# A change to a kernel

A Trainium2 kernel in raw Bass. Each change is traced through the code before it is run; then its result is given, and at the end why.

## The inputs

The reference program's inputs, by name, type and shape:

~~~text
x: float32 [128, 128, 384]
adj: float32 [128, 128, 128]
L0_gnn_Wl: float32 [2, 384, 384]
L0_gnn_bl: float32 [2, 384]
L0_gnn_Ws: float32 [2, 384, 384]
L0_gnn_bs: float32 [2, 384]
L0_gnn_Wr: float32 [2, 384, 384]
L0_gnn_br: float32 [2, 384]
L0_gnn_ln_w: float32 [2, 384]
L0_gnn_ln_b: float32 [2, 384]
L0_ffn_enc_w: float32 [384, 64]
L0_ffn_enc_b: float32 [64]
L0_ffn_sw_w: float32 [64, 8]
L0_ffn_sw_b: float32 [8]
L0_ffn_w1: float32 [8, 384, 64]
L0_ffn_b1: float32 [8, 64]
L0_ffn_w2: float32 [8, 64, 384]
L0_ffn_b2: float32 [8, 384]
~~~

## The kernel

This version passes the check below. Parts that the changes do not touch are left out, as marked.

~~~python
from contextlib import ExitStack
import numpy as np
import concourse.bass as bass
from concourse import mybir
F32 = mybir.dt.float32
F32R = mybir.dt.float32r
I32 = mybir.dt.int32
U32 = mybir.dt.uint32
ALU = mybir.AluOpType
ACT = mybir.ActivationFunctionType
AX_X = mybir.AxisListType.X
P = 128
LN_INPUT_EPS = 1e-5
LN_LAYER_EPS = 1e-12
DENOM_EPS = 1e-10
ADJS = 4
BODY = 8
HIGH, LOW = 64, 96
def build(nc, x, adj, Wl, bl, Ws, bs, Wr, br, ln_w, ln_b,
          enc_w, enc_b, sw_w, sw_b, w1, b1, w2, b2, out):
    B, S, D = x.shape
    L = Wl.shape[0]
    C = D // P
    E, _, R = w1.shape
    TOKENS = B * S
    T = 2
    TILE = T * P
    TILES = TOKENS // TILE + E
    CAP = TOKENS + TILE
    TAIL = E * CAP
    WORDS = D + 4
    SCALE, SHIFT, PROB, ID = D, D + 1, D + 2, D + 3
    BATCH = 4
    RING = 8
    TILES_OF = TOKENS // TILE
    assert S == P and D == C * P and C == 3 and L == 2 and 2 * R == P and B % RING == 0 and CAP % P == 0
    assert TILES % RING == 0 and TILES >= 2 * RING and E <= P
    ctx = ExitStack()
    with ctx:
        def sb(name, shape, dt=F32, where=ctx):
            return where.enter_context(nc.sbuf_tensor(name, shape, dt))
        def sem(name):
            return ctx.enter_context(nc.semaphore(name))
        def per_layer(name):
            return [sem(f"{name}{l}") for l in range(L)]
        buckets = nc.dram_tensor("buckets", [TAIL + TILE, WORDS], F32, kind="Internal").ap()
        bank = [ctx.enter_context(nc.psum_tensor(f"bank{k}", [P, 512], F32)) for k in range(8)]
        ident = sb("ident", [P, P])
# ... lines 49 to 52 left out
        b1_col = sb("b1_col", [P, E])
        tile_row = sb("tile_row", [1, TILES], I32)
        tile_expert = sb("tile_expert", [1, TILES], I32)
        const_in, ffn_in = sem("const_in"), sem("ffn_in")
        wt_in = [sem(f"wt_in{l}") for l in range(L)]
        zeroed, ident_made, ident_r_made = sem("zeroed"), sem("ident_made"), sem("ident_r_made")
        filled, route_consts_made = sem("filled"), sem("route_consts_made")
# ... lines 60 to 65 left out
        scattered = [sem(f"scattered{k}") for k in range(RING)]
        pads_made, pads_stored = sem("pads_made"), sem("pads_stored")
        ids_made, pads_cleared, row_consts = sem("ids_made"), sem("pads_cleared"), sem("row_consts")
        ends_done, ends_ready, tiles_ready = sem("ends_done"), sem("ends_ready"), sem("tiles_ready")
        gnn_ctx = ExitStack()
        with gnn_ctx:
            wT_hi = sb("wT_hi", [P, L, 3, C, D], F32R, gnn_ctx)
# ... lines 73 to 76 left out
            def ring_sb(n, name, shape, dt=F32):
                return [sb(f"{name}{k}", shape, dt, gnn_ctx) for k in range(n)]
# ... lines 79 to 107 left out
            pads = sb("pads", [P, T, WORDS], F32, gnn_ctx)
# ... lines 109 to 120 left out
            ones = sb("ones", [P, P], F32, gnn_ctx)
            earlier = sb("earlier", [P, P], F32, gnn_ctx)
# ... lines 123 to 134 left out
            counts = ring_sb(2, "counts", [P, BATCH + 1, E])
            w2_spare_top = ring_sb(2, "w2_spare_top", [P, D], F32R)
            w2_spare_bottom = ring_sb(2, "w2_spare_bottom", [P, D], F32R)
            one_row = {}
            for name, shape in (("ends", [1, E]), ("bases", [1, E]), ("held", [1, E]), ("starts", [1, E, TILES_OF]),
                                ("filled_tiles", [1, E, TILES_OF]), ("tiles_of", [1, E]), ("lower", [1, E, E]),
                                ("lower_tiles", [1, E, E]), ("tiles_upto", [1, E]), ("skip", [1, E]),
                                ("numbers", [1, TILES, E]), ("behind", [1, TILES, E]), ("skipped", [1, TILES, E]),
                                ("expert", [1, TILES]), ("row", [1, TILES]), ("rows_before", [1, TILES])):
                one_row[name] = sb(name, shape, F32, gnn_ctx)
            end_words = sb("end_words", [1, E], I32, gnn_ctx)
            x_loaded = [sem(f"x_loaded{k}") for k in range(2)]
            xres_loaded = sem("xres_loaded")
            adj_loaded = [sem(f"adj_loaded{k}") for k in range(ADJS)]
# ... lines 149 to 155 left out
                "carried", "first_added", "second_added", "third_added", "counts_ready"))
            places_done, placed_done, dest_done, ids_done, ids_moved, dest_ready = map(sem, (
                "places_done", "placed_done", "dest_done", "ids_done", "ids_moved", "dest_ready"))
            table = sem("table")
            bias_loaded = sem("bias_loaded")
            ln1_bn_done, ln1_stats_done = sem("ln1_bn_done"), sem("ln1_stats_done")
            ln1_eps_added, ln1_rstd_done, ln1_scale_ready = sem("ln1_eps_added"), sem("ln1_rstd_done"), sem("ln1_scale_ready")
# ... lines 163 to 182 left out
            SCORES, EXPO, TURNED = slice(0, P), slice(P, 2 * P), slice(0, P)
            TURNED_X1, TURNED_X1_LAST = slice(2 * P, 4 * P), slice(3 * P, 4 * P)
            logits_of = score_bank[:, 2 * P:2 * P + BATCH * E]
            places_of = score_bank[:, 2 * P + BATCH * E:2 * P + 2 * BATCH * E]
            ends_of = score_bank[:, 2 * P + 2 * BATCH * E:2 * P + 2 * BATCH * E + E]
            route_parts = setup_bank[:, C * P:C * P + (C + 1) * E]
            weight_banks = (bank[4], bank[5], bank[6])
            LAG = 2
            UNITS = L * B
            LOOP = 4 * RING
            FIRST, LAST = LAG + 1 + 3 * RING, B - 2 - ADJS
            assert (LAST + 1 - FIRST) % LOOP == 0 and RING % ADJS == 0 and FIRST % 2 == 1
            TURN_LAG, LOGIT_LAG, CHOICE_LAG, PLACE_LAG, SCATTER_LAG = LAG + 2, LAG + 3, LAG + 4, LAG + 5, LAG + 6
# ... lines 196 to 224 left out
            def later(n):
                return not isinstance(n, int) or n > 0
            def steps(eng, step):
                for i in range(0, FIRST):
                    step(i, i)
                with eng.Fori(0, (LAST + 1 - FIRST) // LOOP) as some:
                    for k in range(LOOP):
                        step(some * LOOP + (FIRST + k), FIRST + k)
                for i in range(LAST + 1, B + SCATTER_LAG):
                    step(i, i)
# ... lines 235 to 248 left out
                return min(UNITS, UNITS - (B + LAG - i)) if isinstance(i, int) and i >= B else 0
            def after(s, batches):
                return not isinstance(s, int) or s >= batches * BATCH
            W_STEP, W_COPIES = 2, 4
            assert W_STEP + 2 * E + 1 <= FIRST
            def w2_turn(i, half):
                n = 2 * (i - W_STEP) + half if isinstance(i, int) else -1
                return divmod(n, W_COPIES) if 0 <= n < W_COPIES * E else None
# ... lines 257 to 259 left out
            CONST_LOADS, BIAS_LOADS, FFN_LOADS = 8, 3, C + 5
            with nc.Block() as block:
                @block.sync
                def _(sp):
# ... lines 264 to 275 left out
                    def step(i, key):
                        if known(i + 3, 0, key + 3):
                            load_x(i + 3, (key + 3) % 2)
                        if known(i + 1, 0, key + 1):
                            load_adj(i + 1, (key + 1) % ADJS)
                        if known(i - LAG, 1, key):
                            load_residual(i - LAG)
# ... lines 283 to 296 left out
                    load_x(2, 0)
                    def first_steps(i, key):
                        step(i, key)
                        if isinstance(i, int) and i == 0:
                            sp.wait_ge(wT_done, 3 * L * C)
                            raw_top, raw_bottom = w2_top[:].bitcast(F32), w2_bottom[:].bitcast(F32)
                            by_row = w2.rearrange("e r d -> r e d")
# ... lines 304 to 311 left out
                                sp.dma_start(raw_bottom[row:row + 1, :, :], b2.rearrange("(o e) d -> o e d", o=1)
                                             ).then_inc(ffn_in, 16)
                    steps(sp, first_steps)
                    sp.wait_ge(pads_made, 1)
                    sp.dma_start(buckets[TAIL:TAIL + TILE, :].rearrange("(p t) w -> p t w", t=T), pads[:]
                                 ).then_inc(pads_stored, 16)
                    sp.wait_ge(ends_ready, 1)
                    for e in range(E):
                        row = sp.value_load(end_words[0:1, e:e + 1], min_val=e * CAP, max_val=e * CAP + TOKENS)
                        sp.dma_start(buckets[bass.ds(row, TILE), :].rearrange("(p t) w -> p t w", t=T), pads[:]
                                     ).then_inc(pads_stored, 16)
                @block.tensor
                def _(pe):
                    def turn_h(v, n):
# ... lines 326 to 454 left out
                    def step(i, key):
                        for half, u, _, v, t in slots(i, key):
                            n = passed(i)
                            if u:
                                n, odd = number(u, half)
                                project_left(u, n, odd)
                                project_right(u, n, odd)
                            turning = half == 1 and sample(i, key, TURN_LAG)
                            routed = half == 0 and sample(i, key, LOGIT_LAG)
                            counted = half == 1 and batch_end(i, key, PLACE_LAG)
                            if routed:
                                logits(*routed, n, u)
                            if counted:
                                places(*counted, n, u)
                            if turning:
                                turn_x1_first(*turning, n)
                            if u:
                                turn_delta(n)
                            if t:
                                turn_h(t, n + 2)
                            if turning:
                                turn_x1_last(*turning, n + 2 if t else UNITS)
                            if v:
                                scores(n + 1)
                                project_self(v, n + 1, 1 - odd)
                            if u:
                                aggregate(n, odd)
                            if u and isinstance(i, int) and i == 0:
                                make_router()
# ... lines 484 to 494 left out
                    pe.wait_ge(placed_done, B)
                    pe.matmul(ends_of, ones[:], counts[(B // BATCH - 1) % 2][:, BATCH, :], start=True, stop=True
                              ).then_inc(ends_done, 1)
                @block.scalar
                def _(act):
                    def exponentials(n, odd):
                        act.wait_ge(negmax_ready, n + 1)
                        act.activation(score_bank[:, EXPO], score_bank[:, SCORES], ACT.Exp, bias=neg_max[odd][:, 0:1],
                                       scale=float(D) ** -0.5, accum_out=exp_sum[odd][:, 0:1]).then_inc(exp_done, 1)
                    def seed_left(u, n):
                        if later(n):
# ... lines 506 to 589 left out
                    def step(i, key):
                        for half, u, _, v, t in slots(i, key):
                            n = passed(i)
                            finished = half == 1 and sample(i, key, LAG + 1)
                            turned_over = half == 0 and sample(i, key, LOGIT_LAG)
                            compared = half == 0 and batch_end(i, key, CHOICE_LAG)
                            if u:
                                n, odd = number(u, half)
                                exponentials(n, odd)
                                seed_left(u, n)
                                seed_right(u, n)
                                if half == (0 if isinstance(i, int) and i < LAG else 1) and known(i + 2, 0, key + 2):
                                    normalise_x(i + 2, key % 2)
                            if turned_over:
                                copy_x1T(turned_over[0], n)
                            if u:
                                self_term(n, odd)
                            if v:
                                seed_self(v, n + 1)
                            if w2_turn(i, half):
                                split_w2(*w2_turn(i, half))
                            if u:
                                high_left(n)
                            if finished:
                                relu(finished[0])
                            if u:
                                high_right(n)
                                high_deltaT(n)
                            if t:
                                copy_hT(n + 2, odd, t[1])
                            if compared:
                                route_odds(compared[0])
# ... lines 622 to 636 left out
                def _(dve):
# ... lines 638 to 813 left out
                                              w2_spare_bottom[e % 2][LOW:P, :].bitcast(F32), ALU.subtract
                                              ).then_inc(w2_low_made, 1)
                    def tile_table():
                        o = one_row
                        dve.wait_ge(ends_done, 1)
                        dve.tensor_copy(end_words[:], ends_of[0:1, :]).then_inc(ends_ready, 1)
                        dve.wait_ge(route_consts_made, 1)
                        dve.tensor_tensor(o["held"][:], ends_of[0:1, :], o["bases"][:], ALU.subtract).then_inc(table, 1)
                        dve.wait_ge(table, 1)
                        dve.tensor_tensor(o["filled_tiles"][:], o["starts"][:],
                                          o["held"][:].unsqueeze(2).broadcast_to([1, E, TILES_OF]), ALU.is_lt
                                          ).then_inc(table, 1)
                        dve.wait_ge(table, 2)
                        dve.tensor_reduce(o["tiles_of"][:], o["filled_tiles"][:], AX_X, ALU.add).then_inc(table, 1)
                        dve.wait_ge(table, 3)
                        dve.tensor_tensor(o["lower_tiles"][:], o["lower"][:],
                                          o["tiles_of"][:].unsqueeze(1).broadcast_to([1, E, E]), ALU.mult
                                          ).then_inc(table, 1)
                        dve.tensor_scalar(o["skip"][:], o["tiles_of"][:], -float(TILE), float(CAP), ALU.mult, ALU.add
                                          ).then_inc(table, 1)
                        dve.wait_ge(table, 5)
                        dve.tensor_reduce(o["tiles_upto"][:], o["lower_tiles"][:], AX_X, ALU.add).then_inc(table, 1)
                        dve.wait_ge(table, 6)
                        dve.tensor_tensor(o["behind"][:], o["numbers"][:],
                                          o["tiles_upto"][:].unsqueeze(1).broadcast_to([1, TILES, E]), ALU.is_ge
                                          ).then_inc(table, 1)
                        dve.wait_ge(table, 7)
                        dve.tensor_reduce(o["expert"][:], o["behind"][:], AX_X, ALU.add).then_inc(table, 1)
                        dve.tensor_tensor(o["skipped"][:], o["behind"][:],
                                          o["skip"][:].unsqueeze(1).broadcast_to([1, TILES, E]), ALU.mult
                                          ).then_inc(table, 1)
                        dve.wait_ge(table, 9)
                        dve.tensor_scalar(tile_expert[:], o["expert"][:], float(E - 1), None, ALU.min).then_inc(table, 1)
                        dve.tensor_reduce(o["rows_before"][:], o["skipped"][:], AX_X, ALU.add).then_inc(table, 1)
                        dve.wait_ge(table, 11)
                        dve.scalar_tensor_tensor(o["row"][:], o["numbers"][:, :, 0], float(TILE), o["rows_before"][:],
                                                 ALU.mult, ALU.add).then_inc(table, 1)
                        dve.wait_ge(table, 12)
                        dve.tensor_scalar(tile_row[:], o["row"][:], float(TAIL), None, ALU.min).then_inc(tiles_ready, 1)
                    def constants():
                        dve.memset(w2_bottom[R:P, :, :].bitcast(F32), 0.0).then_inc(w2_cleared, 1)
                        dve.memset(pads[:], 0.0).then_inc(pads_cleared, 1)
                        dve.memset(ones[:], 1.0).then_inc(filled, 1)
                        for e in range(E):
                            dve.memset(counts[1][:, BATCH, e:e + 1], float(e * (CAP // P))).then_inc(filled, 1)
                        dve.wait_ge(ident_made, 1)
                        dve.tensor_copy(ident_r[:], ident[:]).then_inc(ident_r_made, 1)
                    def centre_encoder():
                        turned_enc = setup_bank[0:R, 0:C * P]
# ... lines 863 to 955 left out
                def _(pool):
# ... lines 957 to 1051 left out
                    def step(i, key):
                        for half, u, w, _, t in slots(i, key):
                            if half == 0 and isinstance(i, int) and i < LAG:
                                x_scale(i + 2)
                            if w:
                                layer_scale(*number(w, 1 - half))
                            if u:
                                n, odd = number(u, half)
                                square_denominator(n, odd)
                            measured = half == 1 and sample(i, key, TURN_LAG)
                            chosen = half == 0 and batch_end(i, key, PLACE_LAG)
                            if chosen:
                                count(*chosen)
                            for s, k, slot in leaving(i, key, half):
                                scatter(s, slot)
                            if u:
                                cut_high(n)
                                cut_low(n)
                            if half == 0 and known(i + 2, 0, key + 2) and not (isinstance(i, int) and i < LAG):
                                x_scale(i + 2)
                            if measured:
                                x1_scale(*measured)
                            if t:
                                split_hT(n + 2, odd)
# ... lines 1076 to 1092 left out
                    pool.wait_ge(pads_cleared, 1)
                    pool.iota(pads[:].bitcast(I32)[:, :, ID], pattern=[[1, T]], base=TOKENS, channel_multiplier=T
                              ).then_inc(pads_made, 1)
                    for name, pattern in (("starts", [[0, E], [TILE, TILES_OF]]), ("numbers", [[1, TILES], [0, E]]),
                                          ("bases", [[CAP, E]]), ("lower", [[1, E], [-1, E]])):
                        pool.iota(one_row[name][:], pattern=pattern, base=0, channel_multiplier=0,
                                  allow_small_or_imprecise_dtypes=True).then_inc(row_consts, 1)
                    pool.wait_ge(row_consts, 4)
                    pool.nop(nofuse=True)
                    pool.tensor_scalar(one_row["lower"][:], one_row["lower"][:], 0.0, None, ALU.is_ge
                                       ).then_inc(route_consts_made, 1)
                    steps(pool, step)
        ffn_ctx = ExitStack()
        with ffn_ctx:
            def ring_sb(n, name, shape, dt=F32):
                return [sb(f"{name}{k}", shape, dt, ffn_ctx) for k in range(n)]
            OUT_RING = 4
            tok = ring_sb(RING, "tok", [P, T, WORDS])
# ... lines 1111 to 1115 left out
            gelu_top = ring_sb(4, "gelu_top", [P, TILE], F32R)
            gelu_bottom = ring_sb(4, "gelu_bottom", [P, TILE], F32R)
            out_rows = ring_sb(OUT_RING, "out_rows", [P, T, D])
            tok_loaded = [sem(f"tok_loaded{k}") for k in range(RING)]
            stored = [sem(f"stored{k}") for k in range(OUT_RING)]
            ones_cleared, ones_set = sem("ones_cleared"), sem("ones_set")
            n2_act_ready, n2_dve_ready, turned, first_copied, last_copied = map(sem, (
                "n2_act_ready", "n2_dve_ready", "turned", "first_copied", "last_copied"))
            w1_picked, b1_picked, hidden_done, gelu_ready, gelu_top_ready, gelu_bottom_ready = map(sem, (
# ... lines 1125 to 1129 left out
            OUTPUT, GELUS, DEPTH = 4, 4, 5
            def tiles(eng, step):
                for i in range(RING):
                    step(i, i)
                with eng.Fori(1, TILES // RING) as block_of:
                    for k in range(RING):
                        step(block_of * RING + k, k)
                for i in range(TILES, TILES + DEPTH):
                    step(i, i % RING)
            def there(j):
                return not isinstance(j, int) or 0 <= j < TILES
            def past(j, n):
                return not isinstance(j, int) or j >= n
            with nc.Block() as block:
                @block.sync
                def _(sp):
                    def load(j, k):
                        if past(j, RING):
                            sp.wait_ge(stored[k % OUT_RING], 16 * T // OUT_RING * (j - RING - k % OUT_RING) + 16 * T)
                        row = sp.value_load(tile_row[0:1, j:j + 1] if isinstance(j, int) else
                                            tile_row[0:1, bass.ds(j, 1)], min_val=0, max_val=TAIL)
                        sp.dma_start(tok[k][:], buckets[bass.ds(row, TILE), :].rearrange("(p t) w -> p t w", t=T)
                                     ).then_inc(tok_loaded[k], 16)
                    for k in range(RING):
                        sp.wait_ge(scattered[k], 16 * (B // RING))
                    sp.wait_ge(pads_stored, 16 * (E + 1))
                    sp.wait_ge(tiles_ready, 1)
                    for j in range(RING):
                        load(j, j)
                    with sp.Fori(1, TILES // RING) as block_of:
                        for k in range(RING):
                            load(block_of * RING + k, k)
                    for k in range(OUT_RING):
                        sp.wait_ge(stored[k], 16 * T * (TILES // OUT_RING))
                @block.tensor
                def _(pe):
                    def turn(j, k):
                        pe.wait_ge(n2_act_ready, j + 1)
                        pe.wait_ge(n2_dve_ready, j + 1)
                        if past(j, 2):
                            pe.wait_ge(first_copied, j - 1)
                            pe.wait_ge(last_copied, j - 1)
                        first, last_bank = turn_banks[k % 2]
                        for c in range(C):
                            o = first[:, c * TILE:(c + 1) * TILE] if c < 2 else last_bank[:, 0:TILE]
                            for t in range(T):
                                last = pe.transpose(o[:, t * P:(t + 1) * P],
                                                    n2_rows[k % 2][:, t, c * P:(c + 1) * P], ident[:])
                        last.then_inc(turned, 1)
                    def hidden(j, k):
                        pe.wait_ge(w1_picked, j + 1)
                        pe.wait_ge(first_copied, j + 1)
                        pe.wait_ge(last_copied, j + 1)
                        if past(j, 2):
                            pe.wait_ge(gelu_ready, j - 1)
                        o = hidden_banks[k % 2][:, 0:TILE]
                        for c in range(C):
                            last = pe.matmul(o, w1_pick[k % 2][:, c, :, :].rearrange("p h r -> p (h r)"),
                                             n2T[k % 2][:, c, :], start=(c == 0), stop=(c == C - 1))
                        last.then_inc(hidden_done, 1)
                    def output(j, k):
                        e = pe.value_load(tile_expert[0:1, j:j + 1] if isinstance(j, int) else
                                          tile_expert[0:1, bass.ds(j, 1)], min_val=0, max_val=E - 1)
                        pe.wait_ge(gelu_top_ready, j + 1)
                        pe.wait_ge(gelu_bottom_ready, j + 1)
                        for t in range(T):
                            if past(j, 1):
                                pe.wait_ge(y_ready, T * (j - 1) + t + 1)
                            o, rows = y_banks[t][:, 0:D], slice(t * P, (t + 1) * P)
                            pe.matmul(o, gelu_top[k % GELUS][:, rows], w2_top[:, e, :], start=True, stop=False)
                            pe.matmul(o, gelu_bottom[k % GELUS][:, rows], w2_bottom[:, e, :], start=False, stop=True
                                      ).then_inc(y_done, 1)
                    def step(i, k):
                        if there(i - 1):
                            turn(i - 1, k - 1)
                        if there(i - 2):
                            hidden(i - 2, k - 2)
                        if there(i - OUTPUT):
                            output(i - OUTPUT, (k - OUTPUT) % RING)
                    pe.wait_ge(tiles_ready, 1)
                    pe.wait_ge(ones_set, 2 * GELUS)
                    tiles(pe, step)
                @block.scalar
                def _(act):
                    def normalise(j, k):
                        act.wait_ge(tok_loaded[k], 16 // RING * (j - k) + 16)
                        if past(j, 2):
                            act.wait_ge(turned, j - 1)
                        act.activation(n2_rows[k % 2][:, 0, :], tok[k][:, 0, 0:D], ACT.Identity,
                                       bias=tok[k][:, 0, SHIFT:SHIFT + 1], scale=tok[k][:, 0, SCALE:SCALE + 1]
                                       ).then_inc(n2_act_ready, 1)
                    def pick_w1(j, k):
                        e = act.value_load(tile_expert[0:1, j:j + 1] if isinstance(j, int) else
                                           tile_expert[0:1, bass.ds(j, 1)], min_val=0, max_val=E - 1)
                        if past(j, 2):
                            act.wait_ge(hidden_done, j - 1)
                        act.copy(w1_pick[k % 2][:], w1_all[:, e, :, :].unsqueeze(2).broadcast_to([P, C, 2, R])
                                 ).then_inc(w1_picked, 1)
                        if past(j, 2):
                            act.wait_ge(gelu_ready, j - 1)
                        act.copy(b1_pick[k % 2][:], b1_col[:, bass.ds(e, 1)]).then_inc(b1_picked, 1)
                    def copy_first(j, k):
                        act.wait_ge(turned, j + 1)
                        if past(j, 2):
                            act.wait_ge(hidden_done, j - 1)
                        act.copy(n2T[k % 2][:, 0:2, :].rearrange("p c t -> p (c t)"), turn_banks[k % 2][0][:, 0:2 * TILE]
                                 ).then_inc(first_copied, 1)
                    def gelu(j, k):
                        act.wait_ge(hidden_done, j + 1)
                        act.wait_ge(b1_picked, j + 1)
                        if past(j, 2):
                            act.wait_ge(gelu_top_ready, j - 1)
                            act.wait_ge(gelu_bottom_ready, j - 1)
                        act.activation(gelu_out[k % 2][:], hidden_banks[k % 2][:, 0:TILE], ACT.Gelu,
                                       bias=b1_pick[k % 2][:, 0:1]).then_inc(gelu_ready, 1)
                    def step(i, k):
                        if there(i):
                            normalise(i, k)
                        if there(i - 1):
                            pick_w1(i - 1, k - 1)
                            copy_first(i - 1, k - 1)
                        if there(i - 2):
                            gelu(i - 2, k - 2)
                    act.wait_ge(tiles_ready, 1)
                    tiles(act, step)
                @block.vector
                def _(dve):
                    def normalise(j, k):
                        dve.wait_ge(tok_loaded[k], 16 // RING * (j - k) + 16)
                        if past(j, 2):
                            dve.wait_ge(turned, j - 1)
# ... lines 1261 to 1285 left out
                    def step(i, k):
                        if there(i - DEPTH):
                            combine(i - DEPTH, (k - DEPTH) % RING)
                        if there(i):
                            normalise(i, k)
                        if there(i - 1):
                            copy_last(i - 1, k - 1)
                        if there(i - 2):
                            gelu_high(i - 2, k - 2)
                            gelu_low(i - 2, k - 2)
# ... lines 1296 to 1298 left out
                    for k in range(GELUS):
                        for row in (HIGH, LOW):
                            dve.memset(gelu_bottom[k][row:row + 1, :].bitcast(F32), 1.0).then_inc(ones_set, 1)
                    tiles(dve, step)
                @block.gpsimd
                def _(pool):
                    def store(j, k):
                        for t in range(T):
                            pool.wait_ge(y_ready, T * j + t + 1)
                            pool.nop(nofuse=True)
                            pool.indirect_dma_start(
                                out.rearrange("b s d -> (b s) d"),
                                bass.IndirectOffsetOnAxis(ap=tok[k][:, t, ID:ID + 1].bitcast(U32), axis=0),
                                out_rows[k % OUT_RING][:, t, :], None, bounds_check=last_token, oob_is_err=False
                            ).then_inc(stored[k % OUT_RING], 16)
                    def step(i, k):
                        if there(i - DEPTH):
                            store(i - DEPTH, (k - DEPTH) % RING)
                    last_token = pool.snap(TOKENS - 1)
                    tiles(pool, step)
_INS = ["x", "adj", "L0_gnn_Wl", "L0_gnn_bl", "L0_gnn_Ws", "L0_gnn_bs", "L0_gnn_Wr", "L0_gnn_br",
        "L0_gnn_ln_w", "L0_gnn_ln_b", "L0_ffn_enc_w", "L0_ffn_enc_b", "L0_ffn_sw_w", "L0_ffn_sw_b",
        "L0_ffn_w1", "L0_ffn_b1", "L0_ffn_w2", "L0_ffn_b2"]
_OUTS = [((128, 128, 384), "float32")]
def kernel(**inputs):
# ... lines 1324 to 1329 left out
    for name in _INS:
        a = _np.ascontiguousarray(inputs[name])
        arrays[f"in_{name}_dram"] = a
        args.append(nc.dram_tensor(f"in_{name}_dram", a.shape, _mybir.dt.from_np(a.dtype), kind="ExternalInput").ap())
    for i, (shape, dtype) in enumerate(_OUTS):
        dt = _mybir.dt.from_np(_np.dtype(dtype))
        args.append(nc.dram_tensor(f"out_{i}_dram", shape, dt, kind="ExternalOutput").ap())
# ... lines 1337 to 1341 left out
~~~

## The check

Each version is built for the chip and then run in the instruction-level simulator with its race detector on. The run must end, and the outputs must be finite and agree with the reference within bounds. A version can fail by a data race, a semaphore race, a deadlock, NaN or inf, wrong values, a read of memory that it has not written, or a refusal by the build. The simulator fills memory that was never written with NaN and refuses most reads of bytes that still belong to an earlier tile.

## Change 1, to the kernel above

~~~diff
--- before.py
+++ after.py
@@ -32,7 +32,7 @@
     SCALE, SHIFT, PROB, ID = D, D + 1, D + 2, D + 3
     BATCH = 4
     RING = 8
-    TILES_OF = TOKENS // TILE
+    FRONT, ROUNDER = TILE, float(1 << 23)
     assert S == P and D == C * P and C == 3 and L == 2 and 2 * R == P and B % RING == 0 and CAP % P == 0
     assert TILES % RING == 0 and TILES >= 2 * RING and E <= P
     ctx = ExitStack()
@@ -66,7 +66,7 @@
         scattered = [sem(f"scattered{k}") for k in range(RING)]
         pads_made, pads_stored = sem("pads_made"), sem("pads_stored")
         ids_made, pads_cleared, row_consts = sem("ids_made"), sem("pads_cleared"), sem("row_consts")
-        ends_done, ends_ready, tiles_ready = sem("ends_done"), sem("ends_ready"), sem("tiles_ready")
+        ends_done, tiles_ready = sem("ends_done"), sem("tiles_ready")
         gnn_ctx = ExitStack()
         with gnn_ctx:
             wT_hi = sb("wT_hi", [P, L, 3, C, D], F32R, gnn_ctx)
@@ -135,14 +135,14 @@
             counts = ring_sb(2, "counts", [P, BATCH + 1, E])
             w2_spare_top = ring_sb(2, "w2_spare_top", [P, D], F32R)
             w2_spare_bottom = ring_sb(2, "w2_spare_bottom", [P, D], F32R)
-            one_row = {}
-            for name, shape in (("ends", [1, E]), ("bases", [1, E]), ("held", [1, E]), ("starts", [1, E, TILES_OF]),
-                                ("filled_tiles", [1, E, TILES_OF]), ("tiles_of", [1, E]), ("lower", [1, E, E]),
-                                ("lower_tiles", [1, E, E]), ("tiles_upto", [1, E]), ("skip", [1, E]),
-                                ("numbers", [1, TILES, E]), ("behind", [1, TILES, E]), ("skipped", [1, TILES, E]),
-                                ("expert", [1, TILES]), ("row", [1, TILES]), ("rows_before", [1, TILES])):
-                one_row[name] = sb(name, shape, F32, gnn_ctx)
-            end_words = sb("end_words", [1, E], I32, gnn_ctx)
+            per_tile = {}
+            for name, shape in (("bases", [P, E]), ("held", [P, E]), ("rough", [P, E]), ("rounded", [P, E]),
+                                ("tiles_of", [P, E]), ("lower", [P, E, E]), ("lower_tiles", [P, E, E]),
+                                ("tiles_upto", [P, E]), ("behind", [P, E]), ("skipped", [P, E]), ("skip", [P, 1]),
+                                ("expert", [P, 1]), ("expert_at_most", [P, 1]), ("experts", [P, E + 1]),
+                                ("ends", [P, E + 1]), ("own_end", [P, E + 1]), ("end", [P, 1]), ("number", [P, 1]),
+                                ("straight", [P, 1]), ("in_expert", [P, 1]), ("in_buckets", [P, 1]), ("row", [P, 1])):
+                per_tile[name] = sb(f"per_tile_{name}", shape, F32, gnn_ctx)
             x_loaded = [sem(f"x_loaded{k}") for k in range(2)]
             xres_loaded = sem("xres_loaded")
             adj_loaded = [sem(f"adj_loaded{k}") for k in range(ADJS)]
@@ -156,7 +156,7 @@
                 "carried", "first_added", "second_added", "third_added", "counts_ready"))
             places_done, placed_done, dest_done, ids_done, ids_moved, dest_ready = map(sem, (
                 "places_done", "placed_done", "dest_done", "ids_done", "ids_moved", "dest_ready"))
-            table = sem("table")
+            table, table_done, table_turned = map(sem, ("table", "table_done", "table_turned"))
             bias_loaded = sem("bias_loaded")
             ln1_bn_done, ln1_stats_done = sem("ln1_bn_done"), sem("ln1_stats_done")
             ln1_eps_added, ln1_rstd_done, ln1_scale_ready = sem("ln1_eps_added"), sem("ln1_rstd_done"), sem("ln1_scale_ready")
@@ -185,6 +185,8 @@
             logits_of = score_bank[:, 2 * P:2 * P + BATCH * E]
             places_of = score_bank[:, 2 * P + BATCH * E:2 * P + 2 * BATCH * E]
             ends_of = score_bank[:, 2 * P + 2 * BATCH * E:2 * P + 2 * BATCH * E + E]
+            rows_of = score_bank[0:1, 2 * P + 3 * BATCH * E:2 * P + 3 * BATCH * E + TILES]
+            experts_of = score_bank[0:1, 2 * P + 3 * BATCH * E + TILES:2 * P + 3 * BATCH * E + 2 * TILES]
             route_parts = setup_bank[:, C * P:C * P + (C + 1) * E]
             weight_banks = (bank[4], bank[5], bank[6])
             LAG = 2
@@ -249,7 +251,7 @@
                 return min(UNITS, UNITS - (B + LAG - i)) if isinstance(i, int) and i >= B else 0
             def after(s, batches):
                 return not isinstance(s, int) or s >= batches * BATCH
-            W_STEP, W_COPIES = 2, 4
+            W_STEP, W_COPIES, PAD_STEP = 2, 4, FIRST - 1
             assert W_STEP + 2 * E + 1 <= FIRST
             def w2_turn(i, half):
                 n = 2 * (i - W_STEP) + half if isinstance(i, int) else -1
@@ -297,6 +299,11 @@
                     load_x(2, 0)
                     def first_steps(i, key):
                         step(i, key)
+                        if isinstance(i, int) and i == PAD_STEP:
+                            sp.wait_ge(pads_made, 1)
+                            for row in [e * CAP for e in range(E)] + [TAIL]:
+                                sp.dma_start(buckets[row:row + TILE, :].rearrange("(p t) w -> p t w", t=T), pads[:]
+                                             ).then_inc(pads_stored, 16)
                         if isinstance(i, int) and i == 0:
                             sp.wait_ge(wT_done, 3 * L * C)
                             raw_top, raw_bottom = w2_top[:].bitcast(F32), w2_bottom[:].bitcast(F32)
@@ -312,14 +319,6 @@
                                 sp.dma_start(raw_bottom[row:row + 1, :, :], b2.rearrange("(o e) d -> o e d", o=1)
                                              ).then_inc(ffn_in, 16)
                     steps(sp, first_steps)
-                    sp.wait_ge(pads_made, 1)
-                    sp.dma_start(buckets[TAIL:TAIL + TILE, :].rearrange("(p t) w -> p t w", t=T), pads[:]
-                                 ).then_inc(pads_stored, 16)
-                    sp.wait_ge(ends_ready, 1)
-                    for e in range(E):
-                        row = sp.value_load(end_words[0:1, e:e + 1], min_val=e * CAP, max_val=e * CAP + TOKENS)
-                        sp.dma_start(buckets[bass.ds(row, TILE), :].rearrange("(p t) w -> p t w", t=T), pads[:]
-                                     ).then_inc(pads_stored, 16)
                 @block.tensor
                 def _(pe):
                     def turn_h(v, n):
@@ -495,6 +494,10 @@
                     pe.wait_ge(placed_done, B)
                     pe.matmul(ends_of, ones[:], counts[(B // BATCH - 1) % 2][:, BATCH, :], start=True, stop=True
                               ).then_inc(ends_done, 1)
+                    pe.wait_ge(table_done, 2)
+                    pe.transpose(rows_of, per_tile["row"][0:TILES, :], ident[0:TILES, 0:TILES])
+                    pe.transpose(experts_of, per_tile["expert_at_most"][0:TILES, :], ident[0:TILES, 0:TILES]
+                                 ).then_inc(table_turned, 1)
                 @block.scalar
                 def _(act):
                     def exponentials(n, odd):
@@ -814,48 +817,57 @@
                                               w2_spare_bottom[e % 2][LOW:P, :].bitcast(F32), ALU.subtract
                                               ).then_inc(w2_low_made, 1)
                     def tile_table():
-                        o = one_row
+                        o = {name: t[0:TILES] for name, t in per_tile.items()}
                         dve.wait_ge(ends_done, 1)
-                        dve.tensor_copy(end_words[:], ends_of[0:1, :]).then_inc(ends_ready, 1)
                         dve.wait_ge(route_consts_made, 1)
-                        dve.tensor_tensor(o["held"][:], ends_of[0:1, :], o["bases"][:], ALU.subtract).then_inc(table, 1)
+                        dve.tensor_tensor(o["held"], ends_of[0:TILES, :], o["bases"], ALU.subtract).then_inc(table, 1)
+                        dve.tensor_copy(o["ends"][:, 0:E], ends_of[0:TILES, :]).then_inc(table, 1)
                         dve.wait_ge(table, 1)
-                        dve.tensor_tensor(o["filled_tiles"][:], o["starts"][:],
-                                          o["held"][:].unsqueeze(2).broadcast_to([1, E, TILES_OF]), ALU.is_lt
+                        dve.tensor_scalar(o["rough"], o["held"], 1.0 / TILE, (TILE - 1) / 2.0 / TILE, ALU.mult, ALU.add
                                           ).then_inc(table, 1)
-                        dve.wait_ge(table, 2)
-                        dve.tensor_reduce(o["tiles_of"][:], o["filled_tiles"][:], AX_X, ALU.add).then_inc(table, 1)
                         dve.wait_ge(table, 3)
-                        dve.tensor_tensor(o["lower_tiles"][:], o["lower"][:],
-                                          o["tiles_of"][:].unsqueeze(1).broadcast_to([1, E, E]), ALU.mult
+                        dve.tensor_scalar(o["rounded"], o["rough"], ROUNDER, None, ALU.add).then_inc(table, 1)
+                        dve.wait_ge(table, 4)
+                        dve.tensor_scalar(o["tiles_of"], o["rounded"], ROUNDER, None, ALU.subtract).then_inc(table, 1)
+                        dve.wait_ge(table, 5)
+                        dve.tensor_tensor(o["lower_tiles"], o["lower"],
+                                          o["tiles_of"].unsqueeze(1).broadcast_to([TILES, E, E]), ALU.mult
                                           ).then_inc(table, 1)
-                        dve.tensor_scalar(o["skip"][:], o["tiles_of"][:], -float(TILE), float(CAP), ALU.mult, ALU.add
+                        dve.wait_ge(table, 6)
+                        dve.tensor_reduce(o["tiles_upto"], o["lower_tiles"], AX_X, ALU.add).then_inc(table, 1)
+                        dve.wait_ge(table, 7)
+                        dve.tensor_scalar(o["behind"], o["tiles_upto"], o["number"][:, 0:1], None, ALU.is_le
                                           ).then_inc(table, 1)
-                        dve.wait_ge(table, 5)
-                        dve.tensor_reduce(o["tiles_upto"][:], o["lower_tiles"][:], AX_X, ALU.add).then_inc(table, 1)
-                        dve.wait_ge(table, 6)
-                        dve.tensor_tensor(o["behind"][:], o["numbers"][:],
-                                          o["tiles_upto"][:].unsqueeze(1).broadcast_to([1, TILES, E]), ALU.is_ge
-                                          ).then_inc(table, 1)
-                        dve.wait_ge(table, 7)
-                        dve.tensor_reduce(o["expert"][:], o["behind"][:], AX_X, ALU.add).then_inc(table, 1)
-                        dve.tensor_tensor(o["skipped"][:], o["behind"][:],
-                                          o["skip"][:].unsqueeze(1).broadcast_to([1, TILES, E]), ALU.mult
-                                          ).then_inc(table, 1)
+                        dve.wait_ge(table, 8)
+                        dve.tensor_reduce(o["expert"], o["behind"], AX_X, ALU.add).then_inc(table, 1)
+                        dve.tensor_tensor_reduce(o["skipped"], o["behind"], o["tiles_of"], 1.0, 0.0, ALU.mult, ALU.add,
+                                                 o["skip"]).then_inc(table, 1)
                         dve.wait_ge(table, 9)
-                        dve.tensor_scalar(tile_expert[:], o["expert"][:], float(E - 1), None, ALU.min).then_inc(table, 1)
-                        dve.tensor_reduce(o["rows_before"][:], o["skipped"][:], AX_X, ALU.add).then_inc(table, 1)
+                        dve.scalar_tensor_tensor(o["own_end"], o["experts"], o["expert"][:, 0:1], o["ends"],
+                                                 ALU.is_equal, ALU.mult).then_inc(table, 1)
+                        dve.tensor_scalar(o["expert_at_most"], o["expert"], float(E - 1), None, ALU.min
+                                          ).then_inc(table_done, 1)
+                        dve.wait_ge(table, 10)
+                        dve.scalar_tensor_tensor(o["in_expert"], o["skip"], -float(TILE), o["straight"],
+                                                 ALU.mult, ALU.add).then_inc(table, 1)
                         dve.wait_ge(table, 11)
-                        dve.scalar_tensor_tensor(o["row"][:], o["numbers"][:, :, 0], float(TILE), o["rows_before"][:],
+                        dve.tensor_reduce(o["end"], o["own_end"], AX_X, ALU.add).then_inc(table, 1)
+                        dve.wait_ge(table, 12)
+                        dve.scalar_tensor_tensor(o["in_buckets"], o["expert"], float(CAP), o["in_expert"],
                                                  ALU.mult, ALU.add).then_inc(table, 1)
-                        dve.wait_ge(table, 12)
-                        dve.tensor_scalar(tile_row[:], o["row"][:], float(TAIL), None, ALU.min).then_inc(tiles_ready, 1)
+                        dve.wait_ge(table, 14)
+                        dve.tensor_scalar(o["row"], o["end"], -float(TILE), o["in_buckets"][:, 0:1], ALU.add, ALU.min
+                                          ).then_inc(table_done, 1)
+                        dve.wait_ge(table_turned, 1)
+                        dve.tensor_copy(tile_row[:], rows_of).then_inc(tiles_ready, 1)
+                        dve.tensor_copy(tile_expert[:], experts_of).then_inc(tiles_ready, 1)
                     def constants():
                         dve.memset(w2_bottom[R:P, :, :].bitcast(F32), 0.0).then_inc(w2_cleared, 1)
                         dve.memset(pads[:], 0.0).then_inc(pads_cleared, 1)
+                        dve.memset(per_tile["ends"][:, E:E + 1], float(TAIL + TILE))
                         dve.memset(ones[:], 1.0).then_inc(filled, 1)
                         for e in range(E):
-                            dve.memset(counts[1][:, BATCH, e:e + 1], float(e * (CAP // P))).then_inc(filled, 1)
+                            dve.memset(counts[1][:, BATCH, e:e + 1], float((e * CAP + FRONT) // P)).then_inc(filled, 1)
                         dve.wait_ge(ident_made, 1)
                         dve.tensor_copy(ident_r[:], ident[:]).then_inc(ident_r_made, 1)
                     def centre_encoder():
@@ -1093,13 +1105,14 @@
                     pool.wait_ge(pads_cleared, 1)
                     pool.iota(pads[:].bitcast(I32)[:, :, ID], pattern=[[1, T]], base=TOKENS, channel_multiplier=T
                               ).then_inc(pads_made, 1)
-                    for name, pattern in (("starts", [[0, E], [TILE, TILES_OF]]), ("numbers", [[1, TILES], [0, E]]),
-                                          ("bases", [[CAP, E]]), ("lower", [[1, E], [-1, E]])):
-                        pool.iota(one_row[name][:], pattern=pattern, base=0, channel_multiplier=0,
+                    for name, pattern, base, by_partition in (
+                            ("bases", [[CAP, E]], FRONT, 0), ("experts", [[1, E + 1]], 0, 0), ("number", [[1, 1]], 0, 1),
+                            ("straight", [[1, 1]], FRONT, TILE), ("lower", [[1, E], [-1, E]], 0, 0)):
+                        pool.iota(per_tile[name][:], pattern=pattern, base=base, channel_multiplier=by_partition,
                                   allow_small_or_imprecise_dtypes=True).then_inc(row_consts, 1)
-                    pool.wait_ge(row_consts, 4)
+                    pool.wait_ge(row_consts, 5)
                     pool.nop(nofuse=True)
-                    pool.tensor_scalar(one_row["lower"][:], one_row["lower"][:], 0.0, None, ALU.is_ge
+                    pool.tensor_scalar(per_tile["lower"][:], per_tile["lower"][:], 0.0, None, ALU.is_ge
                                        ).then_inc(route_consts_made, 1)
                     steps(pool, step)
         ffn_ctx = ExitStack()
@@ -1153,7 +1166,7 @@
                     for k in range(RING):
                         sp.wait_ge(scattered[k], 16 * (B // RING))
                     sp.wait_ge(pads_stored, 16 * (E + 1))
-                    sp.wait_ge(tiles_ready, 1)
+                    sp.wait_ge(tiles_ready, 2)
                     for j in range(RING):
                         load(j, j)
                     with sp.Fori(1, TILES // RING) as block_of:
@@ -1206,7 +1219,7 @@
                             hidden(i - 2, k - 2)
                         if there(i - OUTPUT):
                             output(i - OUTPUT, (k - OUTPUT) % RING)
-                    pe.wait_ge(tiles_ready, 1)
+                    pe.wait_ge(tiles_ready, 2)
                     pe.wait_ge(ones_set, 2 * GELUS)
                     tiles(pe, step)
                 @block.scalar
@@ -1250,7 +1263,7 @@
                             copy_first(i - 1, k - 1)
                         if there(i - 2):
                             gelu(i - 2, k - 2)
-                    act.wait_ge(tiles_ready, 1)
+                    act.wait_ge(tiles_ready, 2)
                     tiles(act, step)
                 @block.vector
                 def _(dve):
~~~

### Trace

1. Hunks in order.
 - Constants: `TILES_OF` goes; `FRONT = TILE` and `ROUNDER = 2^23` come.
 - Semaphores: `ends_ready` goes; `table_done` and `table_turned` come.
 - SBUF: `one_row` and `end_words` become `per_tile`, mostly `[P, E]` or `[P, 1]`.
 - PSUM: `rows_of` and `experts_of` are added in `score_bank`.
 - SP: pad stores move from the end to step `PAD_STEP`, at fixed rows.
 - PE: two transposes follow the `ends_of` matmul.
 - DVE: `tile_table` is rewritten, `ends[:, E]` gets a memset, and the first `counts` carry gains `FRONT`.
 - Pool: five iotas replace four.
 - Second block: SP, PE and ACT wait for `tiles_ready` 2.

2. Sizes. The output shape gives B=128, S=128, D=384, so TOKENS=16384 and TILE=256. TILES=64+E must divide by 8, and `W_STEP + 2 * E + 1 <= FIRST` with FIRST=2+1+24=27 limits E to 12, so E=8. Then TILES=72, CAP=16640, TAIL=133120, and `buckets` has 133376 rows. LAST=122, so the loop covers 96 steps in 3 trips of 32. PAD_STEP=26 is in the unrolled part, where `isinstance(i, int)` holds.

3. Space. The old rows included `numbers`, `behind` and `skipped` at 2304 bytes each and two of 2048 bytes. The new largest are two of 256 bytes. SBUF use shrinks. The PSUM columns are: `places_of` 288 to 319, `ends_of` 320 to 327, `rows_of` 352 to 423, `experts_of` 424 to 495. All lie below 512 and do not overlap.

4. Do the bucket regions still hold everything? The carry is (e*16640+256)/128 = 130e+2 per partition, an integer. Summed by `ones` over 128 partitions it gives e*CAP+256, plus the count. The end for a full expert is e*CAP+256+16384 = (e+1)*CAP, exactly the next region. `destinations` is left out; the printed matmul shows that the carry contains the base, and the old code had its base in the same place.

5. Pads. SP stores 256 rows at e*CAP for e=0..7 and at TAIL: 9 DMAs, 9*16=144, matching `16 * (E + 1)`. Do they race with Pool's scatters? Tokens start at e*CAP+256 and pads stop at e*CAP+255, so the bytes are disjoint. `pads_made` is incremented before `steps(pool, step)`, after `pads_cleared` from `constants`; neither needs SP to pass step 26. No cycle appears.

6. Ceiling arithmetic. rough = held/256 + 255/512. For held=0 it is 0.498, for 1 it is 257/512 > 0.5, for 256 it is 1.498, for 257 it is 1.502. Adding 2^23 in one instruction that writes fp32 rounds to an integer, and subtracting gives 0, 1, 1, 2. VectorE computes in fp32, and every value has few bits. `bases` is e*CAP+256, so `held` is the count.

7. Table lookup, partition p as tile number. `lower[e, e']` is e−e' ≥ 0, so `tiles_upto` is an inclusive sum. `behind` is `tiles_upto <= number`, the old comparison turned round. Example with counts 300, 10: tiles 2, 1, upto 2, 3.
 - p=0: expert 0, in_buckets 256, end−256 = 300, row 256.
 - p=1: in_buckets 512, row = min(300, 512) = 300, covering rows 300..555, and the tokens end at 555.
 - p=2: expert 1, skip=2, in_expert = 256+512−512 = 256, in_buckets = CAP+256, end−256 = CAP+10. It covers CAP+10..CAP+265: 246 pads and 10 tokens.
 - A tile past all experts has expert 8, column 8 of `ends` is TAIL+256, and in_buckets ≥ TAIL+256, so the row is TAIL. `value_load` allows TAIL, and `expert_at_most` is 7.
 At most 71 tiles are needed for 8 partly filled experts, below 72.

8. The last tile of an expert with more than 256 tokens, where their count is not a multiple of 256, overlaps the previous one: rows 300..511 above are processed twice. Both tiles store the same `out` rows by indirect DMA. Are those stores ordered? `pool.wait_ge(y_ready, T * j + t + 1)` orders nothing between two stores, and the Trainium skill's DMA page says two DMAs through one engine are not ordered. The values are the same up to rounding: same token, same expert, row-wise arithmetic. Wrong values do not follow. Whether the race detector compares the actual rows of two scatters is not settled by the code. A whole-tensor view is excluded, because the earlier version already had unordered stores to `out` and unordered pad and scatter writes to `buckets`. This remains the riskiest access; no wait closes it.

9. `table` values in order: held 1, ends 2, rough 3, rounded 4, tiles_of 5, lower_tiles 6, tiles_upto 7, behind 8, expert 9, skip 10, own_end 11, in_expert 12, end 13, in_buckets 14. Is each wait enough? rough waits 1 (held); rounded 3; tiles_of 4; lower_tiles 5; tiles_upto 6; behind 7; expert and skip 8; own_end and expert_at_most 9, which also covers ends; in_expert 10, for skip; end 11; in_buckets 12; row 14, covering end and in_buckets. Wait 1 with two increments issued, wait 9 with 10 issued, wait 10 with 11, wait 11 with 12 and wait 12 with 13 rely on VectorE's increments coming in order; its queue is strict FIFO per the skill. Each count names one instruction.

10. Who writes `ends[:, E:E+1]`? The memset in `constants` has no increment. Its reader `own_end` is on the same engine, after `dve.wait_ge(table, 9)`, on increments of much later DVE instructions. With in-order execution the memset has finished long before, and the skill's stale-read case is between consecutive ops. The remaining `per_tile` constants come from Pool: five iotas, `row_consts` 5, then `route_consts_made`, which DVE waits on before reading `bases`.

11. Operands. `ends_of[0:TILES, :]` is the one PSUM input, with SBUF `bases`. The scalar pointers `number`, `expert` and `in_buckets` are fp32 `[72, 1]`, starting in partition 0 like their tensors. `tensor_tensor_reduce` gets output, two inputs, scale, start, two ops and an accumulator; its result is awaited by count 10. Nothing printed contradicts that order of arguments.

12. Transposes. PE waits `table_done` 2: expert_at_most gives 1, row gives 2, in DVE order. Input `[72, 1]` with a 72×72 identity gives `[1, 72]` fp32 in PSUM. DVE's reads of `ends_of` in that bank come before `table_done` 2, and DVE reads the result only after `table_turned`, which the second transpose raises; matmuls complete in program order. DVE waits for PE and PE for an earlier DVE step, so there is no cycle. Other readers of `score_bank` feed the counts behind `placed_done` B, as for the `ends_of` matmul.

13. Consumers. `tile_row` and `tile_expert` are copied with casts to int32 of exact integers, giving `tiles_ready` 2. SP, PE and ACT wait for 2 before `value_load`. Removing `ends_ready` removes only the reads of `end_words`; no printed user is left.

14. Weighing. Arithmetic, counts, bounds and space close. The duplicate stores to `out` are the one open access: data equal up to rounding keeps the values right, but a detector exact on indirect rows could report it. The un-signalled memset is lesser, closed by the later `table` waits. The forecast is a pass, with a data race as the main alternative.

Verdict before the run: it passes the check (chance of passing: 72 in 100).

### Result

The version failed with a data race.

~~~text
RaceCondition: Single-core race (core 0)
WRITE(out_0_dram) without proper synchronization with prior op WRITE(out_0_dram) that updates stored0 to 16, but this WRITE only waited on stored0 >= 0. Both are SDMA packets (numbered per (queue, engine) ring, over the whole run, in the order their producers registered them): prior is packet #128 on SWDGE queue 0 (qPoolDynamic) engine 1; current is packet #130 on SWDGE queue 0 (qPoolDynamic) engine 0: different SDMA engines of one queue, and nothing but a waited semaphore orders packets across engines. Remedy: wait the earlier DMA's semaphore before issuing the later one, or keep every packet [cut]
Prior Instruction I-29352 :  PL DMACopy out=[dt.float32@out_0_dram_set:[[384, 16384], [1, 384]]] in=[dt.float32@out_rows0_set:[[768, 128], [1, 384]], dt.uint32@tok0_set+387:[[776, 128], [1, 1]], R[Pool_val_16383_29350]] queue=qPoolDynamic mode=Copy oob_is_err=False cce_op=AluOpType.bypass single_packet=False ant_dge_precooked=False  update:S[stored0]+=16
Current Instruction I-29362 :  PL DMACopy out=[dt.float32@out_0_dram_set:[[384, 16384], [1, 384]]] in=[dt.float32@out_rows1_set:[[768, 128], [1, 384]], dt.uint32@tok1_set+387:[[776, 128], [1, 1]], R[Pool_val_16383_29360]] queue=qPoolDynamic mode=Copy oob_is_err=False cce_op=AluOpType.bypass single_packet=False ant_dge_precooked=False  update:S[stored1]+=16
~~~

## Trying a fix

Step 8 found it: I-29352 stores tile 0 (`out_rows0`, `stored0`), I-29362 tile 1 (`out_rows1`, `stored1`), both writing `out_0_dram`, on engines 1 and 0, with only `stored0 >= 0` waited. Pool must wait for the preceding tile's full `stored` count. The message's remedy is cut.

~~~diff
--- before.py
+++ after.py
@@ -1317,4 +1317,7 @@
                 def _(pool):
                     def store(j, k):
+                        if past(j, 1):
+                            before = (k - 1) % OUT_RING
+                            pool.wait_ge(stored[before], 16 * T // OUT_RING * (j - 1 - before) + 16 * T)
                         for t in range(T):
                             pool.wait_ge(y_ready, T * j + t + 1)
~~~

Only an expert's last two tiles share token rows, and the wait before each tile covers both halves of its predecessor: 32 for tile 0, 64 for tile 4. Later increments of that semaphore are issued after the wait, and the awaited stores need nothing later, so neither a semaphore race nor a deadlock should appear. The remaining risks are one more computed count per looped tile on Pool and wrong values that the race hid. A pass is likely. Chance of passing: 86 in 100.

The patched version passed the check.

The run confirms that the added `stored` wait removes the reported race, and that no other fault stops the check; it was not run on a chip. It cures the fault but adds order that most tiles do not need: disjoint successive tiles give up overlapping stores. "Pool must wait" is too strong, since storing each token once would also do. Only the end of the message's remedy is cut: its first half, to wait for the earlier DMA's semaphore before issuing the later one, is printed, and the patch does that.

## Why change 1 failed

The rule is in the message: "nothing but a waited semaphore orders packets across engines". Within one ring, a later write is not ordered after an earlier write either. The earlier kernel also left these stores unordered, but no token row lay in two of its tiles, and its last tiles ran on into pads.

On a chip, both writers carry the same token through the same expert, so either order leaves values equal up to rounding. By the printed code only the checker objects (not run).

The trace in hindsight. Step 8 found the fault and then discounted it. It left open whether the detector compares rows, and let equal data make the overlap seem mild.

A data race needs only two accesses to the same memory, at least one of them a write, that nothing orders; equal values do not remove that. The pass of the earlier kernel, which step 8 cites, showed only that unordered stores to disjoint rows are accepted. It gave no cover for overlapping ones.

Step 14 then placed a fault that needs only an expert holding more than one tile, and not an exact multiple of `TILE`, below a pass.

The unsignalled memset called lesser in step 14 is left as it was in the patched version. Step 11 closed the argument order of `tensor_tensor_reduce` on the absence of contradiction; the patched version keeps that call too.

To carry over. When a change makes tiles overlap, for instance so that the last one ends at the data's end, check every store indexed from those tiles for rows written twice, and require a completion wait or a dropped duplicate even where both writers hold the same value.
